# Pair-interaction stage: split-field slots, look-ahead schedule and diagonal pairs reworked

A Trainium2 kernel in raw Bass, reviewed for correctness before it was run.

## The reference

~~~python
import numpy as np
import jax
import jax.numpy as jnp
def _softmax(x, axis=-1):
    return jax.nn.softmax(x, axis=axis)
def _gelu(x):
    return jax.nn.gelu(x, approximate=True)
def _silu(x):
    return jax.nn.silu(x)
def _sigmoid(x):
    return jax.nn.sigmoid(x)
def _layernorm(x, axis=-1, eps=1e-05):
    m = jnp.mean(x, axis=axis, keepdims=True)
    v = jnp.var(x, axis=axis, keepdims=True)
    return (x - m) / jnp.sqrt(v + eps)
def _scatter_add(tgt, idx, src, axis=0):
    return tgt.at[idx].add(src)
def _segment_sum(src, seg, n):
    return jax.ops.segment_sum(src, seg, n)
kernel_name = 'mk_dlrm_tower_d1_rec_r8_fd3d3f'
def setup_inputs(seed: int=0):
    np.random.seed(seed)
    _w = jnp.asarray
    def _rec_inputs():
        import jax
        import jax.numpy as jnp
        _tk = jax.random.key(seed)
        dense_ctx = jax.random.normal(jax.random.fold_in(_tk, 190), (2048, 16), jnp.float32)
        ids = jnp.stack([jax.random.randint(jax.random.fold_in(_tk, 200 + f), (2048,), 0, v, jnp.int32) for f, v in enumerate([1000, 1000, 1250, 12500, 1250, 125000, 125000, 12500, 12500, 1250, 1000, 1250, 1250, 1250, 12500, 125000, 1250, 1250, 1250, 1000, 1000, 12500, 12500, 1000, 12500, 1000, 1250, 1250, 1250, 1250, 1250, 1250])], axis=1)
        tbl_0 = 0.05 * jax.random.normal(jax.random.fold_in(_tk, 500 + 0), (1000, 64), jnp.float32)
        tbl_1 = 0.05 * jax.random.normal(jax.random.fold_in(_tk, 500 + 1), (1000, 64), jnp.float32)
        tbl_2 = 0.05 * jax.random.normal(jax.random.fold_in(_tk, 500 + 2), (1250, 64), jnp.float32)
        tbl_3 = 0.05 * jax.random.normal(jax.random.fold_in(_tk, 500 + 3), (12500, 64), jnp.float32)
        tbl_4 = 0.05 * jax.random.normal(jax.random.fold_in(_tk, 500 + 4), (1250, 64), jnp.float32)
        tbl_5 = 0.05 * jax.random.normal(jax.random.fold_in(_tk, 500 + 5), (125000, 64), jnp.float32)
        tbl_6 = 0.05 * jax.random.normal(jax.random.fold_in(_tk, 500 + 6), (125000, 64), jnp.float32)
        tbl_7 = 0.05 * jax.random.normal(jax.random.fold_in(_tk, 500 + 7), (12500, 64), jnp.float32)
        tbl_8 = 0.05 * jax.random.normal(jax.random.fold_in(_tk, 500 + 8), (12500, 64), jnp.float32)
        tbl_9 = 0.05 * jax.random.normal(jax.random.fold_in(_tk, 500 + 9), (1250, 64), jnp.float32)
        tbl_10 = 0.05 * jax.random.normal(jax.random.fold_in(_tk, 500 + 10), (1000, 64), jnp.float32)
        tbl_11 = 0.05 * jax.random.normal(jax.random.fold_in(_tk, 500 + 11), (1250, 64), jnp.float32)
        tbl_12 = 0.05 * jax.random.normal(jax.random.fold_in(_tk, 500 + 12), (1250, 64), jnp.float32)
        tbl_13 = 0.05 * jax.random.normal(jax.random.fold_in(_tk, 500 + 13), (1250, 64), jnp.float32)
        tbl_14 = 0.05 * jax.random.normal(jax.random.fold_in(_tk, 500 + 14), (12500, 64), jnp.float32)
        tbl_15 = 0.05 * jax.random.normal(jax.random.fold_in(_tk, 500 + 15), (125000, 64), jnp.float32)
        tbl_16 = 0.05 * jax.random.normal(jax.random.fold_in(_tk, 500 + 16), (1250, 64), jnp.float32)
        tbl_17 = 0.05 * jax.random.normal(jax.random.fold_in(_tk, 500 + 17), (1250, 64), jnp.float32)
        tbl_18 = 0.05 * jax.random.normal(jax.random.fold_in(_tk, 500 + 18), (1250, 64), jnp.float32)
        tbl_19 = 0.05 * jax.random.normal(jax.random.fold_in(_tk, 500 + 19), (1000, 64), jnp.float32)
        tbl_20 = 0.05 * jax.random.normal(jax.random.fold_in(_tk, 500 + 20), (1000, 64), jnp.float32)
        tbl_21 = 0.05 * jax.random.normal(jax.random.fold_in(_tk, 500 + 21), (12500, 64), jnp.float32)
        tbl_22 = 0.05 * jax.random.normal(jax.random.fold_in(_tk, 500 + 22), (12500, 64), jnp.float32)
        tbl_23 = 0.05 * jax.random.normal(jax.random.fold_in(_tk, 500 + 23), (1000, 64), jnp.float32)
        tbl_24 = 0.05 * jax.random.normal(jax.random.fold_in(_tk, 500 + 24), (12500, 64), jnp.float32)
        tbl_25 = 0.05 * jax.random.normal(jax.random.fold_in(_tk, 500 + 25), (1000, 64), jnp.float32)
        tbl_26 = 0.05 * jax.random.normal(jax.random.fold_in(_tk, 500 + 26), (1250, 64), jnp.float32)
        tbl_27 = 0.05 * jax.random.normal(jax.random.fold_in(_tk, 500 + 27), (1250, 64), jnp.float32)
        tbl_28 = 0.05 * jax.random.normal(jax.random.fold_in(_tk, 500 + 28), (1250, 64), jnp.float32)
        tbl_29 = 0.05 * jax.random.normal(jax.random.fold_in(_tk, 500 + 29), (1250, 64), jnp.float32)
        tbl_30 = 0.05 * jax.random.normal(jax.random.fold_in(_tk, 500 + 30), (1250, 64), jnp.float32)
        tbl_31 = 0.05 * jax.random.normal(jax.random.fold_in(_tk, 500 + 31), (1250, 64), jnp.float32)
        _rk = jax.random.fold_in(_tk, 7)
        W_top1 = 0.0441942 * jax.random.normal(jax.random.fold_in(_tk, 801), (512, 512), jnp.float32)
        W_top2 = 0.0441942 * jax.random.normal(jax.random.fold_in(_tk, 802), (512, 256), jnp.float32)
        W_top3 = 0.0625 * jax.random.normal(jax.random.fold_in(_tk, 803), (256, 1), jnp.float32)
        b_top1 = jnp.zeros((512,), jnp.float32)
        b_top2 = jnp.zeros((256,), jnp.float32)
        return (dense_ctx, ids, tbl_0, tbl_1, tbl_2, tbl_3, tbl_4, tbl_5, tbl_6, tbl_7, tbl_8, tbl_9, tbl_10, tbl_11, tbl_12, tbl_13, tbl_14, tbl_15, tbl_16, tbl_17, tbl_18, tbl_19, tbl_20, tbl_21, tbl_22, tbl_23, tbl_24, tbl_25, tbl_26, tbl_27, tbl_28, tbl_29, tbl_30, tbl_31, W_top1, b_top1, W_top2, b_top2, W_top3)
    dense_ctx, ids, tbl_0, tbl_1, tbl_2, tbl_3, tbl_4, tbl_5, tbl_6, tbl_7, tbl_8, tbl_9, tbl_10, tbl_11, tbl_12, tbl_13, tbl_14, tbl_15, tbl_16, tbl_17, tbl_18, tbl_19, tbl_20, tbl_21, tbl_22, tbl_23, tbl_24, tbl_25, tbl_26, tbl_27, tbl_28, tbl_29, tbl_30, tbl_31, W_top1, b_top1, W_top2, b_top2, W_top3 = _rec_inputs()
    def _L0_rec_setup():
        import jax, jax.numpy as jnp
        import numpy as np
        B, F, E = (512, 32, 64)
        P = F * (F - 1) // 2
        key = jax.random.key(seed)
        k1, k2 = jax.random.split(key)
        x = jax.random.normal(k1, (B, F, E), dtype=jnp.float32)
        kernel = jax.random.normal(k2, (E, P, E), dtype=jnp.float32) * 0.05
        return {'x': x, 'kernel': kernel}
    _L0_rec_all = _L0_rec_setup()
    _L0_rec_in = {k: v for k, v in _L0_rec_all.items() if k in ('kernel',)}
    del _L0_rec_all
    return {'dense_ctx': dense_ctx, 'ids': ids, 'tbl_0': tbl_0, 'tbl_1': tbl_1, 'tbl_2': tbl_2, 'tbl_3': tbl_3, 'tbl_4': tbl_4, 'tbl_5': tbl_5, 'tbl_6': tbl_6, 'tbl_7': tbl_7, 'tbl_8': tbl_8, 'tbl_9': tbl_9, 'tbl_10': tbl_10, 'tbl_11': tbl_11, 'tbl_12': tbl_12, 'tbl_13': tbl_13, 'tbl_14': tbl_14, 'tbl_15': tbl_15, 'tbl_16': tbl_16, 'tbl_17': tbl_17, 'tbl_18': tbl_18, 'tbl_19': tbl_19, 'tbl_20': tbl_20, 'tbl_21': tbl_21, 'tbl_22': tbl_22, 'tbl_23': tbl_23, 'tbl_24': tbl_24, 'tbl_25': tbl_25, 'tbl_26': tbl_26, 'tbl_27': tbl_27, 'tbl_28': tbl_28, 'tbl_29': tbl_29, 'tbl_30': tbl_30, 'tbl_31': tbl_31, 'W_top1': W_top1, 'b_top1': b_top1, 'W_top2': W_top2, 'b_top2': b_top2, 'W_top3': W_top3, 'L0_rec_kernel': _L0_rec_in['kernel']}
def reference(dense_ctx, ids, tbl_0, tbl_1, tbl_2, tbl_3, tbl_4, tbl_5, tbl_6, tbl_7, tbl_8, tbl_9, tbl_10, tbl_11, tbl_12, tbl_13, tbl_14, tbl_15, tbl_16, tbl_17, tbl_18, tbl_19, tbl_20, tbl_21, tbl_22, tbl_23, tbl_24, tbl_25, tbl_26, tbl_27, tbl_28, tbl_29, tbl_30, tbl_31, W_top1, b_top1, W_top2, b_top2, W_top3, L0_rec_kernel):
    import jax
    import jax.numpy as jnp
    def _L0_rec_ref(x, kernel):
        import jax, jax.numpy as jnp
        import numpy as np
        B, F, E = (512, 32, 64)
        P = F * (F - 1) // 2
        nf = x.shape[1]
        row_idx, col_idx = np.triu_indices(nf, k=1)
        p = x[:, row_idx, :]
        q = x[:, col_idx, :]
        kp = jnp.einsum('bpe,fpe,bpf->bp', p, kernel, q)
        return kp
    e = jnp.stack([tbl_0[ids[:, 0]], tbl_1[ids[:, 1]], tbl_2[ids[:, 2]], tbl_3[ids[:, 3]], tbl_4[ids[:, 4]], tbl_5[ids[:, 5]], tbl_6[ids[:, 6]], tbl_7[ids[:, 7]], tbl_8[ids[:, 8]], tbl_9[ids[:, 9]], tbl_10[ids[:, 10]], tbl_11[ids[:, 11]], tbl_12[ids[:, 12]], tbl_13[ids[:, 13]], tbl_14[ids[:, 14]], tbl_15[ids[:, 15]], tbl_16[ids[:, 16]], tbl_17[ids[:, 17]], tbl_18[ids[:, 18]], tbl_19[ids[:, 19]], tbl_20[ids[:, 20]], tbl_21[ids[:, 21]], tbl_22[ids[:, 22]], tbl_23[ids[:, 23]], tbl_24[ids[:, 24]], tbl_25[ids[:, 25]], tbl_26[ids[:, 26]], tbl_27[ids[:, 27]], tbl_28[ids[:, 28]], tbl_29[ids[:, 29]], tbl_30[ids[:, 30]], tbl_31[ids[:, 31]]], axis=1)
    z = _L0_rec_ref(e, L0_rec_kernel)
    z = z.reshape(z.shape[0], -1)
    h = jnp.concatenate([z, dense_ctx], axis=1)
    h = jnp.maximum(h @ W_top1 + b_top1, 0.0)
    h = jnp.maximum(h @ W_top2 + b_top2, 0.0)
    y = h @ W_top3
    return y
_drawn_inputs = setup_inputs
def setup_inputs(seed=0):
    import zlib
    import numpy as np
    out = dict(_drawn_inputs(seed))
    spreads = {'b_top1': (0.0, 0.1), 'b_top2': (0.0, 0.1)}
    factors = {'tbl_0': 6.411,
     'tbl_1': 6.147,
     'tbl_2': 5.83,
     'tbl_3': 5.56,
     'tbl_4': 4.783,
     'tbl_5': 6.163,
     'tbl_6': 5.811,
     'tbl_7': 4.851,
     'tbl_8': 5.701,
     'tbl_9': 5.501,
     'tbl_10': 5.629,
     'tbl_11': 5.298,
     'tbl_12': 5.386,
     'tbl_13': 5.036,
     'tbl_14': 5.854,
     'tbl_15': 5.466,
     'tbl_16': 5.235,
     'tbl_17': 5.766,
     'tbl_18': 5.137,
     'tbl_19': 5.536,
     'tbl_20': 5.433,
     'tbl_21': 5.701,
     'tbl_22': 5.942,
     'tbl_23': 5.769,
     'tbl_24': 5.762,
     'tbl_25': 5.344,
     'tbl_26': 5.616,
     'tbl_27': 5.485,
     'tbl_28': 6.007,
     'tbl_29': 5.548,
     'tbl_30': 5.655,
     'tbl_31': 6.104}
    for name, (base, spread) in spreads.items():
        noise = np.random.default_rng([zlib.crc32(name.encode()), seed]).standard_normal(out[name].shape)
        drawn = base * np.exp(spread * noise) if base else spread * noise
        out[name] = jnp.asarray(drawn.astype(out[name].dtype))
    for name, factor in factors.items():
        out[name] = (out[name] * factor).astype(out[name].dtype)
    return out
~~~

## The kernel before

This version passed the check below.

~~~python
from contextlib import ExitStack
import concourse.bass as bass
from concourse import mybir
F32 = mybir.dt.float32
F32R = mybir.dt.float32r
I32 = mybir.dt.int32
ALU = mybir.AluOpType
ACT = mybir.ActivationFunctionType
P = 128
BATCH, FIELDS, E = 2048, 32, 64
PAIRS = FIELDS * (FIELDS - 1) // 2
DENSE, H1, H2 = 16, 512, 256
CHUNK = 512
CHUNKS = BATCH // CHUNK
SUBS = CHUNK // P
GROUPS = FIELDS // 2
ROW_SLOTS = 8
TWICE_SLOTS = 2
SPLIT_SLOTS = 4
PROD_SLOTS = 4
RAW_UNDER = 8
STAGE_SLOTS = GROUPS - 1 - RAW_UNDER
AHEAD = 5
DOUBLED_AHEAD = 2
EARLY_FIELDS = 10
DELAY = 2
FIRST_STAGES = [8, 10, 14, 18, 22, 26]
KT = H1 // P
OT = H1 // P
HT = H2 // P
SEL_ROWS = 32
LAST_ROWS = SEL_ROWS - DENSE // 4
def plan_units():
    units = []
    for g in range(1, GROUPS):
        if g % 2:
            units.append(("diag", g // 2))
        units += [("full", a, g) for a in range(g)]
    return units
UNITS = plan_units()
NU = len(UNITS)
UNIT_COLS = [3 * E if u[0] == "diag" else 4 * E for u in UNITS]
COL_OF = [sum(UNIT_COLS[:n]) for n in range(NU)]
KW_COLS = sum(UNIT_COLS)
STAGE_RATE = [0, 3, 3, 2, 1.3, .8, .4, .4]
STAGE_COLS = 8 * E
STAGES = -(-KW_COLS // STAGE_COLS)
UNIT_AT = {u: n for n, u in enumerate(UNITS)}
GROUP_OF = [2 * u[1] + 1 if u[0] == "diag" else u[2] for u in UNITS]
def sum_plan():
    return [(n, x) for n, u in enumerate(UNITS) for x in range(1 if u[0] == "diag" else 2)]
SUMS = sum_plan()
PER_TILE = 4 * SEL_ROWS // 2
def pairs_of(n, x):
    u = UNITS[n]
    if u[0] == "diag":
        return [(4 * u[1], 4 * u[1] + 1), (4 * u[1] + 2, 4 * u[1] + 3)]
    return [(2 * u[1], 2 * u[2] + x), (2 * u[1] + 1, 2 * u[2] + x)]
def last_unit_of(f):
    if f % FIELDS == 0:
        return -1
    return UNIT_AT[("diag", f // 4)] if f % 4 == 1 else UNIT_AT[("full", f // 2 - 1, f // 2)]
def plan_events():
    after = {}
    for f in range(AHEAD, FIELDS + AHEAD):
        free = last_unit_of(f - SPLIT_SLOTS)
        g = f // 2 - 1
        if f < EARLY_FIELDS:
            at = free
        elif f < FIELDS:
            at = UNIT_AT[("full", 0, g)] + (1 if f % 2 == 0 else g // 2)
        elif f < FIELDS + 2:
            at = UNIT_AT[("full", 0, GROUPS - 1)] + (3 if f % 2 == 0 else 7)
        else:
            at = NU - 1
        after.setdefault(at, []).append(f)
    events = []
    for n in range(NU):
        events += [("unit", n)] + [("prep", f) for f in after.get(n, [])]
    return events
EVENTS = plan_events()
def plan_vector_events():
    events = [e for e in EVENTS if e[0] == "unit"]
    for f in reversed(range(AHEAD, FIELDS + AHEAD)):
        at = [e for e in EVENTS[:EVENTS.index(("prep", f))] if e[0] == "unit"][-1][1]
        if f < FIELDS:
            at = max(at, min(at + DELAY, GROUP_OF.index(f // 2) - 2))
        elif f < FIELDS + 2:
            at += DELAY
        events.insert(events.index(("unit", at)) + 1, ("prep", f))
    return events
VECTOR_EVENTS = plan_vector_events()
def plan_sums_at():
    at, issued = [], 0
    for kind, n in EVENTS:
        ready = sum(s[0] <= n - 2 for s in SUMS) if kind == "unit" else 0
        todo = []
        while ready - issued >= 4:
            todo += range(issued, issued + 4)
            issued += 4
        if kind == "unit" and issued < sum(s[0] <= n - PROD_SLOTS + 1 for s in SUMS):
            todo += range(issued, ready)
            issued = ready
        at.append(todo)
    return at, list(range(issued, len(SUMS)))
SUMS_AT, SUMS_LEFT = plan_sums_at()
def stages_of(n):
    return -(-(COL_OF[n] + UNIT_COLS[n]) // STAGE_COLS)
def stage_target(n):
    last = [e for e in EVENTS[:EVENTS.index(("prep", 2 * RAW_UNDER))] if e[0] == "unit"][-1][1]
    at = [FIRST_STAGES[-1]]
    for m in range(last + 1):
        at.append(at[-1] + STAGE_RATE[min(GROUP_OF[m],len(STAGE_RATE)-1)])
    return min(STAGES, int(at[n + 1] if n < last else STAGES))
Z_LOADS = 5
MLP_LOADS = 2 + 4 + (CHUNKS - 1) * Z_LOADS
def tower_kernel(nc, ids, dense_t, k_units, w1, b1, w2, b2, w3, tables, y_out):
    ctx = ExitStack()
    with ctx:
        def sb(name, shape, dt=F32):
            return ctx.enter_context(nc.sbuf_tensor(name, shape, dt))
        def ps(name, shape):
            return ctx.enter_context(nc.psum_tensor(name, shape, F32))
        def sem(name):
            return ctx.enter_context(nc.semaphore(name))
        kw_at = -(-nc.sbuf_base // 32) * 32
        kw = sb("kw", [P, KW_COLS], F32R)
        x_pair_at = -(-nc.sbuf_base // 32) * 32
        x_pair = sb("x_pair", [P, GROUPS - 1, CHUNK])
        z_out = sb("z_out", [P, CHUNK])
        x_diag = sb("x_diag", [P, CHUNK])
        x_high = sb("x_high", [P, SPLIT_SLOTS, CHUNK], F32R)
        x_low = sb("x_low", [P, SPLIT_SLOTS, CHUNK], F32R)
        prod = sb("prod", [P, PROD_SLOTS, 2, CHUNK])
        rows = sb("rows", [P, ROW_SLOTS, SUBS, E])
        rows_twice = sb("rows_twice", [P, TWICE_SLOTS, SUBS, 2, E])
        idx = sb("idx", [P, 2, FIELDS // 2 * SUBS], I32)
        ident = sb("ident", [P, P])
        sel = sb("sel", [P, 2 * SEL_ROWS])
        b1_sb = sb("b1_sb", [P, OT])
        b2_sb = sb("b2_sb", [P, HT])
        w3_sb = sb("w3_sb", [P, HT])
        k_raw = nc.alloc_sbuf_tensor_at("k_raw", [P, STAGE_SLOTS, STAGE_COLS], F32,
                                        offset=x_pair_at + RAW_UNDER * CHUNK * 4)
        taken = [kw_at]
        def over_kw(name, shape):
            t = nc.alloc_sbuf_tensor_at(name, shape, F32, offset=taken[0])
            n = 4
            for d in shape[1:]:
                n *= d
            taken[0] += n
            return t
        z_in = over_kw("z_in", [P, CHUNKS, KT, CHUNK])
        w1_sb = over_kw("w1_sb", [P, KT, H1])
        w2_sb = over_kw("w2_sb", [P, OT, H2])
        units_under_loads = sum(4 * col < taken[0] - kw_at for col in COL_OF)
        h1_sb = over_kw("h1_sb", [P, OT, CHUNK])
        h2_sb = over_kw("h2_sb", [P, HT, CHUNK])
        y_sb = over_kw("y_sb", [1, BATCH])
        assert taken[0] - kw_at <= KW_COLS * 4
        z_dram = nc.dram_tensor("z_scratch", [CHUNKS, KT, P, CHUNK], F32, kind="Internal").ap()
        t_ps = [ps(f"t_ps{i}", [P, 2, CHUNK]) for i in range(2)]
        z_ps = [ps(f"z_ps{i}", [P, CHUNK]) for i in range(2)]
        xt_ps = [ps(f"xt_ps{i}", [P, CHUNK]) for i in range(2)]
        idx_landed = [sem(f"idx_landed{i}") for i in range(2)]
        rows_landed = [sem(f"rows_landed{i}") for i in range(ROW_SLOTS)]
        k_landed = [sem(f"k_landed{i}") for i in range(STAGE_SLOTS)]
        small_landed = sem("small_landed")
        zeros_set = sem("zeros_set")
        ident_set = sem("ident_set")
        sel_zeros_set = sem("sel_zeros_set")
        sel_set = sem("sel_set")
        field_turn = sem("field_turn")
        rows_doubled = sem("rows_doubled")
        xt_ready = sem("xt_ready")
        x_copied = sem("x_copied")
        x_ready = sem("x_ready")
        k_high = sem("k_high")
        k_ready = sem("k_ready")
        t_ready = sem("t_ready")
        prod_ready = sem("prod_ready")
        prod_used = sem("prod_used")
        z_copied = sem("z_copied")
        z_stored = sem("z_stored")
        mlp_landed = sem("mlp_landed")
        z_last_landed = sem("z_last_landed")
        h1_summed = sem("h1_summed")
        h1_ready = sem("h1_ready")
        h2_summed = sem("h2_summed")
        h2_ready = sem("h2_ready")
        y_summed = sem("y_summed")
        y_ready = sem("y_ready")
        y_stored = sem("y_stored")
        block = ctx.enter_context(nc.Block())
        @block.sync
        def _(sp):
            def load_idx(c, half):
                sp.dma_start(idx[:, half, :], ids[c, half]).then_inc(idx_landed[half], 16)
            for half in range(2):
                load_idx(0, half)
            for s in range(STAGES):
                slot = s % STAGE_SLOTS
                if s >= STAGE_SLOTS:
                    sp.wait_ge(k_ready, s - STAGE_SLOTS + 1)
                lo, hi = s * STAGE_COLS, min((s + 1) * STAGE_COLS, KW_COLS)
                for half in range(2):
                    sp.dma_start(k_raw[64 * half:64 * half + 64, slot, 0:hi - lo], k_units[:, lo:hi]).then_inc(k_landed[slot], 16)
                if s == 4:
                    sp.dma_start(b1_sb[:, :], b1).then_inc(small_landed, 16)
                    sp.dma_start(b2_sb[:, :], b2).then_inc(small_landed, 16)
                    sp.dma_start(w3_sb[:, :], w3).then_inc(small_landed, 16)
            def store_z(c, k):
                sp.wait_ge(z_copied, c * KT + k + 1)
                sp.dma_start(z_dram[c, k], z_out[:, :]).then_inc(z_stored, 16)
            def next_idx(c, half):
                sp.wait_ge(rows_doubled, c * FIELDS + (half + 1) * (FIELDS // 2))
                load_idx(c + 1, half)
            def load_z(c, landed):
                sp.dma_start(z_in[:, c, 0:KT - 1, :], z_dram[c, 0:KT - 1].rearrange("k p b -> p k b")
                             ).then_inc(landed, 16)
                for q in range(4):
                    own = slice(SEL_ROWS * q, SEL_ROWS * q + LAST_ROWS)
                    sp.dma_start(z_in[own, c, KT - 1, :], z_dram[c, KT - 1, own, :]).then_inc(landed, 16)
            with sp.Fori(0, CHUNKS - 1) as c:
                store_z(c, 0)
                next_idx(c, 0)
                store_z(c, 1)
                store_z(c, 2)
                next_idx(c, 1)
                store_z(c, 3)
            store_z(CHUNKS - 1, 0)
            next_idx(CHUNKS - 1, 0)
            store_z(CHUNKS - 1, 1)
            sp.wait_ge(t_ready, (CHUNKS - 1) * NU + units_under_loads)
            sp.wait_ge(z_stored, (CHUNKS - 1) * KT * 16)
            sp.dma_start(w1_sb[:, :, :], w1).then_inc(mlp_landed, 16)
            sp.dma_start(w2_sb[:, :, :], w2).then_inc(mlp_landed, 16)
            for q in range(4):
                sp.dma_start(z_in[SEL_ROWS * q + LAST_ROWS:SEL_ROWS * (q + 1), :, KT - 1, :],
                             dense_t[q * (DENSE // 4):(q + 1) * (DENSE // 4), :].rearrange("d (c b) -> d c b", c=CHUNKS)
                             ).then_inc(mlp_landed, 16)
            for c in range(CHUNKS - 1):
                load_z(c, mlp_landed)
            store_z(CHUNKS - 1, 2)
            store_z(CHUNKS - 1, 3)
            sp.wait_ge(z_stored, CHUNKS * KT * 16)
            load_z(CHUNKS - 1, z_last_landed)
            sp.wait_ge(y_ready, CHUNKS)
            sp.dma_start(y_out, y_sb[:, :]).then_inc(y_stored, 16)
            sp.wait_ge(y_stored, 16)
        @block.gpsimd
        def _(pool):
            nc.gpsimd.memset(ident[:, :], 0.0).then_inc(zeros_set, 1)
            pool.wait_ge(zeros_set, 1)
            nc.gpsimd.affine_select(out=ident[:, :], in_=ident[:, :], compare_op=ALU.not_equal, fill=1.0,
                                    base=0, pattern=[[-1, P]], channel_multiplier=1).then_inc(ident_set, 1)
            def gather(c, f, first):
                half, at = f // (FIELDS // 2), f % (FIELDS // 2)
                if at == 0:
                    pool.wait_ge(idx_landed[half], c * 16 + 16)
                if not first or f >= ROW_SLOTS:
                    pool.wait_ge(rows_doubled, c * FIELDS + f - ROW_SLOTS + 1)
                pool.sem_inc(field_turn, 1)
                for t in range(SUBS):
                    nc.gpsimd.indirect_dma_start(
                        out=rows[:, f % ROW_SLOTS, t, :], out_offset=None, in_=tables[f],
                        in_offset=bass.IndirectOffsetOnAxis(ap=idx[:, half, at * SUBS + t:at * SUBS + t + 1], axis=0),
                    ).then_inc(rows_landed[f % ROW_SLOTS], 16)
            for f in range(FIELDS):
                gather(0, f, True)
            with pool.Fori(1, CHUNKS) as c:
                for f in range(FIELDS):
                    gather(c, f, False)
            for f in range(AHEAD + DOUBLED_AHEAD):
                gather(CHUNKS, f, False)
        @block.scalar
        def _(act):
            def double_rows(c, f):
                gathers = (c * (FIELDS // ROW_SLOTS) + f // ROW_SLOTS + 1) * SUBS
                act.wait_ge(rows_landed[f % ROW_SLOTS], gathers * 16)
                nc.scalar.activation(rows_twice[:, f % TWICE_SLOTS, :, :, :],
                                     rows[:, f % ROW_SLOTS, :, None, :].to_broadcast([P, SUBS, 2, E]),
                                     ACT.Copy).then_inc(rows_doubled, 1)
            def split_high(s):
                act.wait_ge(k_landed[s % STAGE_SLOTS], 32 * (s // STAGE_SLOTS + 1))
                lo, hi = s * STAGE_COLS, min((s + 1) * STAGE_COLS, KW_COLS)
                nc.scalar.activation(kw[:, lo:hi], k_raw[:, s % STAGE_SLOTS, 0:hi - lo], ACT.Copy).then_inc(k_high, 1)
            def copy_field(c, f, first):
                act.wait_ge(xt_ready, c * FIELDS + f + 1)
                xt, g = xt_ps[f % 2], f % FIELDS // 2
                if f % 4 == 2:
                    if f >= AHEAD:
                        act.wait_ge(prod_ready, c * NU + UNIT_AT[("diag", f // 4 - 1)] + 1)
                    act.wait_ge(x_copied, c * FIELDS + f - 1)
                    nc.scalar.activation(x_diag[0:64, :], x_pair[0:64, g - 1, :], ACT.Copy)
                    nc.scalar.activation(x_diag[64:128, :], xt[64:128, :], ACT.Copy)
                side = slice(64, 128) if f % 2 else slice(0, 64)
                if first and f == 2 * RAW_UNDER:
                    act.wait_ge(k_ready, STAGES)
                if f >= FIELDS:
                    act.wait_ge(prod_ready, c * NU + UNIT_AT[("full", g, GROUPS - 1)] + 1)
                if f % FIELDS == 0:
                    nc.scalar.activation(x_pair[side, g, :], xt[side, :], ACT.Copy).then_inc(x_copied, 1)
                    return
                if g < GROUPS - 1:
                    nc.scalar.activation(x_pair[side, g, :], xt[side, :], ACT.Copy)
                if f >= AHEAD and (f - SPLIT_SLOTS) % FIELDS:
                    act.wait_ge(t_ready, c * NU + last_unit_of(f - SPLIT_SLOTS) + 1)
                nc.scalar.activation(x_high[:, f % SPLIT_SLOTS, :], xt[:, :], ACT.Copy).then_inc(x_copied, 1)
            def copy_z(c, k, first):
                last_sum = min((k + 1) * PER_TILE, len(SUMS)) - 1
                act.wait_ge(prod_used, c * NU + SUMS[last_sum][0] + 1)
                if not first or k >= 1:
                    act.wait_ge(z_stored, (c * KT + k) * 16)
                nc.scalar.activation(z_out[:, :], z_ps[k % 2][:, :], ACT.Copy).then_inc(z_copied, 1)
            def chunk(c, first):
                staged, issued, copied = FIRST_STAGES[-1], 0, 0
                for todo, (kind, n) in zip(SUMS_AT, EVENTS):
                    if kind == "unit":
                        while first and staged < stage_target(n):
                            split_high(staged)
                            staged += 1
                    else:
                        copy_field(c, n, first)
                        double_rows(c, n + DOUBLED_AHEAD)
                    if copied < (issued - 1) // PER_TILE:
                        copy_z(c, copied, first)
                        copied += 1
                    issued += len(todo)
                for k in range(copied, KT):
                    copy_z(c, k, first)
            def split_first(f):
                for s in range(FIRST_STAGES[f - 1] if f else 0, FIRST_STAGES[f]):
                    split_high(s)
            split_first(0)
            for f in range(DOUBLED_AHEAD):
                double_rows(0, f)
            for f in range(AHEAD):
                copy_field(0, f, True)
                split_first(f + 1)
                double_rows(0, f + DOUBLED_AHEAD)
            chunk(0, True)
            with act.Fori(1, CHUNKS) as c:
                chunk(c, False)
            def relu_1(n, first):
                for o in range(OT):
                    act.wait_ge(h1_summed, n * OT + o + 1)
                    if not first and o == 0:
                        act.wait_ge(h2_summed, n * HT)
                    nc.scalar.activation(h1_sb[:, o, :], t_ps[o // 2][:, o % 2, :], ACT.Relu,
                                         bias=b1_sb[:, o:o + 1]).then_inc(h1_ready, 1)
            def relu_2(n, first):
                for o in range(HT):
                    act.wait_ge(h2_summed, n * HT + o + 1)
                    if not first and o == 0:
                        act.wait_ge(y_summed, n)
                    nc.scalar.activation(h2_sb[:, o, :], z_ps[o][:, :], ACT.Relu,
                                         bias=b2_sb[:, o:o + 1]).then_inc(h2_ready, 1)
            act.wait_ge(small_landed, 48)
            relu_1(0, True)
            relu_2(0, True)
            with act.Fori(1, CHUNKS - 1) as n:
                relu_1(n, False)
                relu_2(n, False)
            relu_1(CHUNKS - 1, False)
            relu_2(CHUNKS - 1, False)
        @block.vector
        def _(dve):
            def split_low(s):
                lo, hi = s * STAGE_COLS, min((s + 1) * STAGE_COLS, KW_COLS)
                dve.wait_ge(k_high, s + 1)
                nc.vector.tensor_tensor(kw[64:128, lo:hi], k_raw[64:128, s % STAGE_SLOTS, 0:hi - lo],
                                        kw[64:128, lo:hi].bitcast(F32), ALU.subtract).then_inc(k_ready, 1)
            def low_part(c, f):
                dve.wait_ge(x_copied, c * FIELDS + f + 1)
                if f % FIELDS == 0:
                    dve.sem_inc(x_ready, 1)
                    return
                slot = f % SPLIT_SLOTS
                nc.vector.tensor_tensor(x_low[:, slot, :], xt_ps[f % 2][:, :], x_high[:, slot, :].bitcast(F32),
                                        ALU.subtract).then_inc(x_ready, 1)
            def multiply(c, n, first):
                dve.wait_ge(t_ready, c * NU + n + 1)
                if not first or n >= PROD_SLOTS:
                    dve.wait_ge(prod_used, c * NU + n - PROD_SLOTS + 1)
                if UNITS[n][0] == "diag":
                    nc.vector.tensor_tensor(prod[:, n % PROD_SLOTS, 0, :], t_ps[n % 2][:, 0, :], x_diag[:, :],
                                            ALU.mult).then_inc(prod_ready, 1)
                else:
                    x_i = x_pair[:, UNITS[n][1]:UNITS[n][1] + 1, :].to_broadcast([P, 2, CHUNK])
                    nc.vector.tensor_tensor(prod[:, n % PROD_SLOTS, :, :], t_ps[n % 2][:, :, :], x_i,
                                            ALU.mult).then_inc(prod_ready, 1)
            def chunk(c, first):
                staged = FIRST_STAGES[-1]
                for kind, n in VECTOR_EVENTS:
                    if kind == "unit":
                        while first and staged < stage_target(n):
                            split_low(staged)
                            staged += 1
                        multiply(c, n, first)
                    else:
                        low_part(c, n)
            nc.vector.memset(sel[:, :], 0.0).then_inc(sel_zeros_set, 1)
            dve.wait_ge(sel_zeros_set, 1)
            nc.vector.memset(sel[0:64, SEL_ROWS - 2:SEL_ROWS - 1], 1.0).then_inc(sel_set, 1)
            nc.vector.memset(sel[64:128, SEL_ROWS - 1:SEL_ROWS], 1.0).then_inc(sel_set, 1)
            for f in range(AHEAD):
                for s in range(FIRST_STAGES[f - 1] if f else 0, FIRST_STAGES[f]):
                    split_low(s)
                low_part(0, f)
            for s in range(FIRST_STAGES[AHEAD - 1], FIRST_STAGES[AHEAD]):
                split_low(s)
            chunk(0, True)
            with dve.Fori(1, CHUNKS) as c:
                chunk(c, False)
            with dve.Fori(0, CHUNKS) as n:
                dve.wait_ge(y_summed, n + 1)
                nc.vector.tensor_copy(y_sb[0:1, bass.ds(n * CHUNK, CHUNK)], xt_ps[0][0:1, :]).then_inc(y_ready, 1)
        @block.tensor
        def _(pe):
            def transpose(c, f, first):
                pe.wait_ge(rows_doubled, c * FIELDS + f + 1)
                if not first or f >= 2:
                    pe.wait_ge(x_ready, c * FIELDS + f - 1)
                for t in range(SUBS):
                    last = nc.tensor.transpose(xt_ps[f % 2][:, t * P:(t + 1) * P],
                                               rows_twice[:, f % TWICE_SLOTS, t, :, :].rearrange("p a e -> p (a e)"),
                                               ident[:, :])
                last.then_inc(xt_ready, 1)
            def contract(c, n, first):
                u = UNITS[n]
                if not first or n >= 2:
                    pe.wait_ge(prod_ready, c * NU + n - 1)
                if n == 0 or GROUP_OF[n] != GROUP_OF[n - 1]:
                    pe.wait_ge(x_ready, c * FIELDS + 2 * GROUP_OF[n] + 2)
                if first:
                    pe.wait_ge(k_ready, stages_of(n))
                for x in range(2):
                    diag = u[0] == "diag"
                    at = COL_OF[n] + (E if diag else P) * x
                    k_part = kw[:, at:at + P]
                    out = t_ps[n % 2][:, 0 if diag else x, :]
                    slot = (4 * u[1] + 1 + 2 * x if diag else 2 * u[2] + x) % SPLIT_SLOTS
                    nc.tensor.matmul(out, k_part, x_high[:, slot, :], start=not (diag and x), stop=False)
                    last = nc.tensor.matmul(out, k_part, x_low[:, slot, :], start=False, stop=not (diag and not x))
                last.then_inc(t_ready, 1)
            def sum_over_e(c, m, first):
                n, x = SUMS[m]
                k, q, r = m // PER_TILE, m % 4, m % PER_TILE // 4
                if m % PER_TILE == 0 and not (first and k < 2):
                    pe.wait_ge(z_copied, c * KT + k - 1)
                if x == 0:
                    pe.wait_ge(prod_ready, c * NU + n + 1)
                mm = nc.tensor.matmul(z_ps[k % 2][SEL_ROWS * q:SEL_ROWS * (q + 1), :],
                                      sel[:, SEL_ROWS - 2 - 2 * r:2 * SEL_ROWS - 2 - 2 * r], prod[:, n % PROD_SLOTS, x, :],
                                      start=r == 0, stop=m + 4 >= len(SUMS) or r == PER_TILE // 4 - 1)
                if m == len(SUMS) - 1 or SUMS[m + 1][0] != n:
                    mm.then_inc(prod_used, 1)
            def chunk(c, first):
                for todo, (kind, n) in zip(SUMS_AT, EVENTS):
                    if kind == "unit":
                        contract(c, n, first)
                    else:
                        transpose(c, n, first)
                    for m in todo:
                        sum_over_e(c, m, first)
                for m in SUMS_LEFT:
                    sum_over_e(c, m, first)
            pe.wait_ge(ident_set, 1)
            pe.wait_ge(sel_set, 2)
            for f in range(AHEAD):
                transpose(0, f, True)
            chunk(0, True)
            with pe.Fori(1, CHUNKS) as c:
                chunk(c, False)
            def layer_1(n, first):
                for o in range(OT):
                    if not first:
                        pe.wait_ge(h1_ready, (n - 1) * OT + o + 1)
                    for k in range(KT):
                        last = nc.tensor.matmul(t_ps[o // 2][:, o % 2, :], w1_sb[:, k, o * P:(o + 1) * P],
                                                z_in[:, n, k, :], start=k == 0, stop=k == KT - 1)
                    last.then_inc(h1_summed, 1)
            def layer_2(n, first):
                pe.wait_ge(h1_ready, (n + 1) * OT)
                for o in range(HT):
                    if not first:
                        pe.wait_ge(h2_ready, (n - 1) * HT + o + 1)
                    for k in range(OT):
                        last = nc.tensor.matmul(z_ps[o][:, :], w2_sb[:, k, o * P:(o + 1) * P], h1_sb[:, k, :],
                                                start=k == 0, stop=k == OT - 1)
                    last.then_inc(h2_summed, 1)
            def layer_3(n, first):
                pe.wait_ge(h2_ready, (n + 1) * HT)
                if not first:
                    pe.wait_ge(y_ready, n)
                for k in range(HT):
                    last = nc.tensor.matmul(xt_ps[0][0:1, :], w3_sb[:, k:k + 1], h2_sb[:, k, :],
                                            start=k == 0, stop=k == HT - 1)
                last.then_inc(y_summed, 1)
            pe.wait_ge(mlp_landed, 16 * MLP_LOADS)
            pe.wait_ge(z_copied, CHUNKS * KT)
            pe.wait_ge(x_ready, CHUNKS * FIELDS + AHEAD)
            pe.wait_ge(small_landed, 48)
            layer_1(0, True)
            layer_1(1, False)
            layer_2(0, True)
            layer_3(0, True)
            with pe.Fori(2, CHUNKS - 1) as n:
                layer_1(n, False)
                layer_2(n - 1, False)
                layer_3(n - 1, False)
            pe.wait_ge(z_last_landed, 16 * Z_LOADS)
            layer_1(CHUNKS - 1, False)
            for n in range(CHUNKS - 2, CHUNKS):
                layer_2(n, False)
                layer_3(n, False)
def kernel(**inputs):
    import numpy as np
    import concourse.bacc as bacc
    from concourse.bass_utils import run_bass_kernel_spmd
    ids = np.asarray(inputs["ids"])
    by_chunk = ids.reshape(CHUNKS, SUBS, P, 2, FIELDS // 2).transpose(0, 3, 2, 4, 1)
    by_chunk = by_chunk.reshape(CHUNKS, 2, P, FIELDS // 2 * SUBS)
    by_chunk = np.concatenate([by_chunk, by_chunk[:1]], axis=0)
    pair_at = {}
    for n, (i, j) in enumerate(zip(*np.triu_indices(FIELDS, k=1))):
        pair_at[int(i), int(j)] = n
    k = np.asarray(inputs["L0_rec_kernel"])
    parts, zeros = [], np.zeros((E, E), k.dtype)
    for n, u in enumerate(UNITS):
        if u[0] == "diag":
            first, second = (k[:, pair_at[pair]] for pair in pairs_of(n, 0))
            parts += [first, zeros, second]
        else:
            parts += [k[:, pair_at[pair]] for x in range(2) for pair in pairs_of(n, x)]
    w1 = np.asarray(inputs["W_top1"])
    order = np.zeros((KT, 4, SEL_ROWS), np.int64)
    for m, (n, x) in enumerate(SUMS):
        for y, pair in enumerate(pairs_of(n, x)):
            order[m // PER_TILE, m % 4, 2 * (m % PER_TILE // 4) + y] = pair_at[pair]
    order[KT - 1, :, LAST_ROWS:] = PAIRS + np.arange(DENSE).reshape(4, DENSE // 4)
    def tiles(a, n):
        return np.ascontiguousarray(a.reshape(n, P, -1).transpose(1, 0, 2))
    arrays = {
        "ids": by_chunk,
        "dense_t": np.asarray(inputs["dense_ctx"]).T,
        "k_units": np.concatenate(parts, axis=1),
        "w1": tiles(w1[order.reshape(-1)], KT),
        "b1": np.asarray(inputs["b_top1"]).reshape(OT, P).T,
        "w2": tiles(np.asarray(inputs["W_top2"]), OT),
        "b2": np.asarray(inputs["b_top2"]).reshape(HT, P).T,
        "w3": np.asarray(inputs["W_top3"]).reshape(HT, P).T,
    }
    arrays |= {f"tbl_{f}": np.asarray(inputs[f"tbl_{f}"]) for f in range(FIELDS)}
    arrays = {name: np.ascontiguousarray(a) for name, a in arrays.items()}
    nc = bacc.Bacc("TRN2", target_bir_lowering=False, num_devices=1)
    ap = {name: nc.dram_tensor(f"{name}_dram", a.shape, mybir.dt.from_np(a.dtype), kind="ExternalInput").ap()
          for name, a in arrays.items()}
    y = nc.dram_tensor("y_dram", (1, BATCH), F32, kind="ExternalOutput").ap()
    tower_kernel(nc, ap["ids"], ap["dense_t"], ap["k_units"], ap["w1"], ap["b1"], ap["w2"], ap["b2"], ap["w3"],
                 [ap[f"tbl_{f}"] for f in range(FIELDS)], y)
    r = run_bass_kernel_spmd(nc, [{f"{name}_dram": a for name, a in arrays.items()}], core_ids=[0])
    return r.results[0]["y_dram"].reshape(BATCH, 1)
~~~

## The change

The change removes the `x_diag` staging tile and its two ScalarE copies per pair of groups. The second diagonal kernel block is stored transposed, so a diagonal unit can multiply directly by halves already in `x_pair`, with field 31 parked in the idle upper half of `z_out`. The freed space pays for half of a fifth high/low split slot, assigned by a hand-made table `SLOT_OF`. With the extra slot, six fields are prepared ahead of each chunk and the next chunk's first fields are spread over the last group's units, so TensorE should wait less at chunk boundaries.

~~~diff
--- before.py
+++ after.py
@@ -15,17 +15,18 @@
 SUBS = CHUNK // P
 GROUPS = FIELDS // 2
 ROW_SLOTS = 8
 TWICE_SLOTS = 2
-SPLIT_SLOTS = 4
+SPLIT_SLOTS = 5
 PROD_SLOTS = 4
 RAW_UNDER = 8
 STAGE_SLOTS = GROUPS - 1 - RAW_UNDER
-AHEAD = 5
+AHEAD = 6
 DOUBLED_AHEAD = 2
 EARLY_FIELDS = 10
+NEXT_AT = [3, 5, 8, 10, 12, 14]
 DELAY = 2
-FIRST_STAGES = [8, 10, 14, 18, 22, 26]
+FIRST_STAGES = [8, 10, 14, 18, 22, 24, 26]
 KT = H1 // P
 OT = H1 // P
 HT = H2 // P
 SEL_ROWS = 32
@@ -55,25 +56,31 @@
     u = UNITS[n]
     if u[0] == "diag":
         return [(4 * u[1], 4 * u[1] + 1), (4 * u[1] + 2, 4 * u[1] + 3)]
     return [(2 * u[1], 2 * u[2] + x), (2 * u[1] + 1, 2 * u[2] + x)]
+def plan_slots():
+    slots = [None, 1, 2, 4]
+    for g in range(2, GROUPS):
+        slots += {3: (1, 2), 4: (4, 0), 5: (3, 1), 6: (2, 4)}.get(g, (1, 2) if g % 2 == 0 and g > 2 else (0, 3))
+    return slots
+SLOT_OF = plan_slots()
 def last_unit_of(f):
-    if f % FIELDS == 0:
-        return -1
     return UNIT_AT[("diag", f // 4)] if f % 4 == 1 else UNIT_AT[("full", f // 2 - 1, f // 2)]
+def slot_free_after(f):
+    for before in range(f - 1, max(0, f - FIELDS), -1):
+        if SLOT_OF[before % FIELDS] == SLOT_OF[f % FIELDS]:
+            return last_unit_of(before) if before < FIELDS else None
+    return None
 def plan_events():
-    after = {}
+    after, at = {}, 0
     for f in range(AHEAD, FIELDS + AHEAD):
-        free = last_unit_of(f - SPLIT_SLOTS)
         g = f // 2 - 1
         if f < EARLY_FIELDS:
-            at = free
+            at = max(at, slot_free_after(f))
         elif f < FIELDS:
             at = UNIT_AT[("full", 0, g)] + (1 if f % 2 == 0 else g // 2)
-        elif f < FIELDS + 2:
-            at = UNIT_AT[("full", 0, GROUPS - 1)] + (3 if f % 2 == 0 else 7)
         else:
-            at = NU - 1
+            at = UNIT_AT[("full", 0, GROUPS - 1)] + NEXT_AT[f - FIELDS]
         after.setdefault(at, []).append(f)
     events = []
     for n in range(NU):
         events += [("unit", n)] + [("prep", f) for f in after.get(n, [])]
@@ -84,9 +91,9 @@
     for f in reversed(range(AHEAD, FIELDS + AHEAD)):
         at = [e for e in EVENTS[:EVENTS.index(("prep", f))] if e[0] == "unit"][-1][1]
         if f < FIELDS:
             at = max(at, min(at + DELAY, GROUP_OF.index(f // 2) - 2))
-        elif f < FIELDS + 2:
+        elif f < FIELDS + 4:
             at += DELAY
         events.insert(events.index(("unit", at)) + 1, ("prep", f))
     return events
 VECTOR_EVENTS = plan_vector_events()
@@ -127,9 +134,8 @@
         kw = sb("kw", [P, KW_COLS], F32R)
         x_pair_at = -(-nc.sbuf_base // 32) * 32
         x_pair = sb("x_pair", [P, GROUPS - 1, CHUNK])
         z_out = sb("z_out", [P, CHUNK])
-        x_diag = sb("x_diag", [P, CHUNK])
         x_high = sb("x_high", [P, SPLIT_SLOTS, CHUNK], F32R)
         x_low = sb("x_low", [P, SPLIT_SLOTS, CHUNK], F32R)
         prod = sb("prod", [P, PROD_SLOTS, 2, CHUNK])
         rows = sb("rows", [P, ROW_SLOTS, SUBS, E])
@@ -287,14 +293,8 @@
                 nc.scalar.activation(kw[:, lo:hi], k_raw[:, s % STAGE_SLOTS, 0:hi - lo], ACT.Copy).then_inc(k_high, 1)
             def copy_field(c, f, first):
                 act.wait_ge(xt_ready, c * FIELDS + f + 1)
                 xt, g = xt_ps[f % 2], f % FIELDS // 2
-                if f % 4 == 2:
-                    if f >= AHEAD:
-                        act.wait_ge(prod_ready, c * NU + UNIT_AT[("diag", f // 4 - 1)] + 1)
-                    act.wait_ge(x_copied, c * FIELDS + f - 1)
-                    nc.scalar.activation(x_diag[0:64, :], x_pair[0:64, g - 1, :], ACT.Copy)
-                    nc.scalar.activation(x_diag[64:128, :], xt[64:128, :], ACT.Copy)
                 side = slice(64, 128) if f % 2 else slice(0, 64)
                 if first and f == 2 * RAW_UNDER:
                     act.wait_ge(k_ready, STAGES)
                 if f >= FIELDS:
@@ -303,19 +303,23 @@
                     nc.scalar.activation(x_pair[side, g, :], xt[side, :], ACT.Copy).then_inc(x_copied, 1)
                     return
                 if g < GROUPS - 1:
                     nc.scalar.activation(x_pair[side, g, :], xt[side, :], ACT.Copy)
-                if f >= AHEAD and (f - SPLIT_SLOTS) % FIELDS:
-                    act.wait_ge(t_ready, c * NU + last_unit_of(f - SPLIT_SLOTS) + 1)
-                nc.scalar.activation(x_high[:, f % SPLIT_SLOTS, :], xt[:, :], ACT.Copy).then_inc(x_copied, 1)
+                elif f == FIELDS - 1:
+                    act.wait_ge(z_stored, (c * KT + KT - 1) * 16)
+                    nc.scalar.activation(z_out[side, :], xt[side, :], ACT.Copy)
+                if f >= AHEAD and slot_free_after(f) is not None:
+                    act.wait_ge(t_ready, c * NU + slot_free_after(f) + 1)
+                nc.scalar.activation(x_high[:, SLOT_OF[f % FIELDS], :], xt[:, :], ACT.Copy).then_inc(x_copied, 1)
             def copy_z(c, k, first):
                 last_sum = min((k + 1) * PER_TILE, len(SUMS)) - 1
                 act.wait_ge(prod_used, c * NU + SUMS[last_sum][0] + 1)
                 if not first or k >= 1:
                     act.wait_ge(z_stored, (c * KT + k) * 16)
                 nc.scalar.activation(z_out[:, :], z_ps[k % 2][:, :], ACT.Copy).then_inc(z_copied, 1)
             def chunk(c, first):
                 staged, issued, copied = FIRST_STAGES[-1], 0, 0
+                assert SUMS[(KT - 1) * PER_TILE - 1][0] + 3 < [e for e in EVENTS[:EVENTS.index(("prep", FIELDS - 1))] if e[0] == "unit"][-1][1]
                 for todo, (kind, n) in zip(SUMS_AT, EVENTS):
                     if kind == "unit":
                         while first and staged < stage_target(n):
                             split_high(staged)
@@ -375,18 +379,22 @@
                 dve.wait_ge(x_copied, c * FIELDS + f + 1)
                 if f % FIELDS == 0:
                     dve.sem_inc(x_ready, 1)
                     return
-                slot = f % SPLIT_SLOTS
+                slot = SLOT_OF[f % FIELDS]
                 nc.vector.tensor_tensor(x_low[:, slot, :], xt_ps[f % 2][:, :], x_high[:, slot, :].bitcast(F32),
                                         ALU.subtract).then_inc(x_ready, 1)
             def multiply(c, n, first):
                 dve.wait_ge(t_ready, c * NU + n + 1)
                 if not first or n >= PROD_SLOTS:
                     dve.wait_ge(prod_used, c * NU + n - PROD_SLOTS + 1)
                 if UNITS[n][0] == "diag":
-                    nc.vector.tensor_tensor(prod[:, n % PROD_SLOTS, 0, :], t_ps[n % 2][:, 0, :], x_diag[:, :],
-                                            ALU.mult).then_inc(prod_ready, 1)
+                    h = UNITS[n][1]
+                    x_odd = x_pair[64:128, 2 * h + 1, :] if 2 * h + 1 < GROUPS - 1 else z_out[64:128, :]
+                    nc.vector.tensor_tensor(prod[0:64, n % PROD_SLOTS, 0, :], t_ps[n % 2][0:64, 0, :],
+                                            x_pair[0:64, 2 * h, :], ALU.mult)
+                    nc.vector.tensor_tensor(prod[64:128, n % PROD_SLOTS, 0, :], t_ps[n % 2][64:128, 0, :],
+                                            x_odd, ALU.mult).then_inc(prod_ready, 1)
                 else:
                     x_i = x_pair[:, UNITS[n][1]:UNITS[n][1] + 1, :].to_broadcast([P, 2, CHUNK])
                     nc.vector.tensor_tensor(prod[:, n % PROD_SLOTS, :, :], t_ps[n % 2][:, :, :], x_i,
                                             ALU.mult).then_inc(prod_ready, 1)
@@ -439,9 +447,9 @@
                     diag = u[0] == "diag"
                     at = COL_OF[n] + (E if diag else P) * x
                     k_part = kw[:, at:at + P]
                     out = t_ps[n % 2][:, 0 if diag else x, :]
-                    slot = (4 * u[1] + 1 + 2 * x if diag else 2 * u[2] + x) % SPLIT_SLOTS
+                    slot = SLOT_OF[4 * u[1] + 1 + x if diag else 2 * u[2] + x]
                     nc.tensor.matmul(out, k_part, x_high[:, slot, :], start=not (diag and x), stop=False)
                     last = nc.tensor.matmul(out, k_part, x_low[:, slot, :], start=False, stop=not (diag and not x))
                 last.then_inc(t_ready, 1)
             def sum_over_e(c, m, first):
@@ -530,9 +538,9 @@
     parts, zeros = [], np.zeros((E, E), k.dtype)
     for n, u in enumerate(UNITS):
         if u[0] == "diag":
             first, second = (k[:, pair_at[pair]] for pair in pairs_of(n, 0))
-            parts += [first, zeros, second]
+            parts += [first, zeros, second.T]
         else:
             parts += [k[:, pair_at[pair]] for x in range(2) for pair in pairs_of(n, x)]
     w1 = np.asarray(inputs["W_top1"])
     order = np.zeros((KT, 4, SEL_ROWS), np.int64)
~~~

## The check

The check is the build for the chip, then a run in the instruction-level simulator with its race detector on. The run must end, and the outputs must be finite and agree with the reference within bounds. The ways it can end:

A. it passes
B. a data race: two accesses to the same memory (SBUF, PSUM or DRAM) that nothing orders, a PSUM bank conflict among them
C. a semaphore race: a wait that different increments can meet, or an increment or clear that is not ordered with a wait and can change what the wait sees
D. deadlock or hang: instructions wait on each other for ever, whether the build finds the cycle, the simulator stops, or the run times out
E. NaN or inf turns up in an output or on the way
F. wrong values: finite, but they differ from the reference by more than the check allows
G. a read of memory that was never written or still holds another tile's data, or an access out of bounds
H. the build refuses the kernel: no space, an operand or instruction that the hardware rules do not allow, or a check of the builder such as low-precision accumulation
I. the chip stops the program with an error

## The review, before the run

**Schedule order across engines (least trusted).** PE and ScalarE walk `EVENTS`; DVE walks `VECTOR_EVENTS`, which delays `low_part`. The early part of both lists changed, so it is traced here.

The units are 0 `diag 0`, 1 `full(0,1)`, 2 `full(0,2)`, 3 `full(1,2)`, 4 `diag 1`. The first slots are fields 1..5 → 1, 2, 4, 0, 3 and fields 6..9 → 1, 2, 4, 0.

`at = max(at, slot_free_after(f))` gives:
- f=6: slot 1, last held by field 1, free after unit 0.
- f=7: slot 2, held by field 2, free after unit 1.
- f=8: slot 4, held by field 3, free after unit 1.
- f=9: slot 0, held by field 4, free after unit 3.

PE therefore runs unit 0, T6, unit 1, T7, T8, unit 2, unit 3, T9.

For DVE, `at = max(at, min(at + DELAY, GROUP_OF.index(f // 2) - 2))` at f=6 is max(0, min(2, 4-2)) = 2. At f=7 it is max(1, min(3, 2)) = 2. DVE therefore runs multiply 0, 1, 2, then low 6, low 7.

T8 reuses `xt_ps[0]` and executes `pe.wait_ge(x_ready, c * FIELDS + f - 1)`, which is 7 in chunk 0. The prologue's `low_part` for fields 0..5 gives 6, and the seventh increment is `low_part(0, 6)`. DVE reaches that only after `multiply(0, 2)`, which waits for `t_ready` 3. That increment comes from `contract(0, 2)`, which PE issues after T8.

PE waits for DVE and DVE waits for PE. ScalarE then stops in `copy_field(0, 8)` on `xt_ready` 9, so it cannot break the cycle.

The old plan was safe. Field 8 was placed after unit 3, while low 6 ran after unit 2. T7, before unit 2, needed only low 5, which ran after unit 0. The new plan moves field 8 two units earlier on PE but still lets DVE delay field 6 past unit 2.

**Chunk tail.** Fields 32..37 sit after units 116, 118, 121, 123, 125 and 127. Field 36 waits for `t_ready` of unit 127, although its event follows unit 125. PE's unit 127 needs only `prod_ready` through unit 125, which DVE does before low 35 and low 36. No cycle there.

**Split slots.** From f=10 to f=31, every `slot_free_after` lies before the event's unit (for example f=21 frees at 40 and runs at 45). Fields 33..37 take slots 1, 2, 4, 0, 3, last used by fields 28, 29, 13, 30, 31. `x_low` is ordered through `x_copied`.

**`z_out` as home of field 31.** `SUMS[191]` belongs to unit 99, so the new assert holds (102 < 105). `copy_z(c, 2)` precedes field 31 on ScalarE. The wait `(c * KT + KT - 1) * 16` covers three stores. `copy_z(c, 3)` waits for `prod_used` of unit 127, after diagonal unit 112 has read. In the last chunk SP delays `store_z(3, 2)` behind `units_under_loads` = 46 units, well before field 31 is needed.

**`x_pair` reuse.** Fields 32..37 wait for `full(g, GROUPS - 1)`. Later groups follow PE's `prod_ready` waits in the next chunk.

**Stages.** `FIRST_STAGES` has AHEAD + 1 = 7 entries, and both splitters walk 0..26 identically. All 63 stages are done at unit 26, before field 16 overwrites `k_raw`.

**Algebra.** `second.T` with field 4h+2 moving and field 4h+3 multiplying gives the same bilinear form. Halves and slots agree with `SLOT_OF[4 * u[1] + 1 + x ...]`. Precision is unchanged.

**Space and operands.** The net growth is 2 KiB, for about 212,300 bytes per partition. The Trainium skill's page "SBUF — State Buffer" puts usable space near 208 KiB (212,992), so this is tight but fits. The half-partition multiplies start all operands on the same partition.

**Races.** No unordered pair was found before the stall. The first diagonal multiply has no increment, but the second follows it on the same engine, as `x_pair` and `x_high` already do on ScalarE.

Chances: A 3%, B 2%, C 0.5%, D 91%, E 0.3%, F 1%, G 0.5%, H 1.5%, I 0.2%.

Forecast: D

## The result

The version deadlocked.

~~~text
DeadlockException: Deadlock detected!
simulate(): machine quiescent with 37 timeline(s) still parked — deadlock:
  core 0 I-1548: parked on SemWait { wait: SyncWait { sync_type: semaphore, id: 124, ant_name: Some("xt_ready"), wait_mode: sem_ge_imm, wait_value: Some(9), wait_reg: None }, receive_overhead_ns: 8 }
  core 0 I-1550: parked on DeviceAcquire { device: Engine { engine: Activation, component: WAIT_STAGE }, role: OTHER, parts: DeviceParts { mask: 65535, mode: 0 } }
  core 0 I-1552: parked on DeviceAcquire { device: Engine { engine: Activation, component: WAIT_STAGE }, role: OTHER, parts: DeviceParts { mask: 65535, mode: 0 } }
  core 0 I-1554: parked on DeviceAcquire { device: Engine { engine: Activation, component: WAIT_STAGE }, role: OTHER, parts: DeviceParts { mask: 65535, mode: 0 } }
  core 0 I-1556: parked on DeviceAcquire { device: Engine { engine: Activation, component: WAIT_STAGE }, role: OTHER, parts: DeviceParts { mask: 65535, mode: 0 } }
  core 0 I-1558: parked on DeviceAcquire { device: Engine { engine: Activation, component: WAIT_STAGE }, role: OTHER, parts: DeviceParts { mask: 65535, mode: 0 } }
  core 0 I-1560: parked on DeviceAcquire { device: Engine { engine: Activation, component: WAIT_STAGE }, role: OTHER, parts: DeviceParts { mask: 65535, mode: 0 } }
  core 0 I-1562: parked on DeviceAcquire { device: Engine { engine: Activation, component: WAIT_STAGE }, role: OTHER, parts: DeviceParts { mask: 65535, mode: 0 } }
  core 0 I-1564: parked on DeviceAcquire { device: Engine { engine: Activation, component: WAIT_STAGE }, role: OTHER, parts: DeviceParts { mask: 65535, mode: 0 } }
  core 0 I-1572: parked on DeviceAcquire { device: Engine { engine: Activation, component: ISSUE_QUEUE }, role: OTHER, parts: DeviceParts { mask: 65535, mode: 0 } }
  core 0 I-175: parked on SemWait { wait: SyncWait { sync_type: semaphore, id: 128, ant_name: Some("k_ready"), wait_mode: sem_ge_imm, wait_value: Some(33), wait_reg: None }, receive_overhead_ns: 0 }
  core 0 I-2334: parked on SemWait { wait: SyncWait { sync_type: semaphore, id: 127, ant_name: Some("k_high"), wait_mode: sem_ge_imm, wait_value: Some(33), wait_reg: None }, receive_overhead_ns: 7 }
  core 0 I-2336: parked on DeviceAcquire { device: Engine { engine: DVE, component: WAIT_STAGE }, role: OTHER, parts: DeviceParts { mask: 65535, mode: 0 } }
  core 0 I-2338: parked on DeviceAcquire { device: Engine { engine: DVE, component: WAIT_STAGE }, role: OTHER, parts: DeviceParts { mask: 65535, mode: 0 } }
  core
~~~

## The repair

A later version passed the same check. Against the failing version:

~~~diff
--- before.py
+++ after.py
@@ -87,14 +87,17 @@
     return events
 EVENTS = plan_events()
 def plan_vector_events():
+    at, unit = {}, 0
+    for kind, n in EVENTS:
+        if kind == "unit":
+            unit = n
+        else:
+            at[n] = unit
     events = [e for e in EVENTS if e[0] == "unit"]
-    for f in reversed(range(AHEAD, FIELDS + AHEAD)):
-        at = [e for e in EVENTS[:EVENTS.index(("prep", f))] if e[0] == "unit"][-1][1]
-        if f < FIELDS:
-            at = max(at, min(at + DELAY, GROUP_OF.index(f // 2) - 2))
-        elif f < FIELDS + 4:
-            at += DELAY
-        events.insert(events.index(("unit", at)) + 1, ("prep", f))
+    for f in reversed(at):
+        group_starts = GROUP_OF.index(f // 2) if f < FIELDS else NU
+        late = max(at[f], min(at[f] + DELAY, group_starts - 2, at.get(f + 2, NU)))
+        events.insert(events.index(("unit", late)) + 1, ("prep", f))
     return events
 VECTOR_EVENTS = plan_vector_events()
 def plan_sums_at():
~~~

## Why

**The lines.** The cycle comes from two plans that no longer agree. PE and ScalarE follow `EVENTS`. DVE follows `VECTOR_EVENTS`, where a field's `low_part` is delayed by `at = max(at, min(at + DELAY, GROUP_OF.index(f // 2) - 2))`. The change moved early fields forward in `EVENTS` with `at = max(at, slot_free_after(f))` but left that delay in place for them.

**Code order at the start of chunk 0.**
- The slots put field 6 after unit 0, fields 7 and 8 after unit 1, and field 9 after unit 3.
- PE: contract 1, transpose 7, transpose 8, contract 2.
- ScalarE: `copy_field` 6, the stage splits of unit 1, `copy_field` 7, `copy_field` 8, the stage splits of unit 2.
- DVE: the splits of unit 1, multiply 1, the splits of unit 2, multiply 2, low 6, low 7. For field 6 the delay gives max(0, min(2, 4 - 2)) = 2.

**Stages.** With rate 3 and 26 stages split up front, `stage_target` is 29, 32 and 35 for units 0, 1 and 2. Stage 32 is therefore the first one split at unit 2, on both engines.

**The cycle that the tool shows.**
- Transpose 8 reuses `xt_ps[0]` and waits for `x_ready` 7. The prologue supplies 6. The seventh increment is low 6.
- Low 6 stands on DVE behind `split_low(32)`, which waits for `k_high` 33. The message shows that wait.
- The 33rd `k_high` is `split_high(32)`, which stands on ScalarE behind `copy_field(0, 8)`. That call waits for `xt_ready` 9, also in the message.
- The ninth `xt_ready` is transpose 8.

SP's wait for `k_ready` 33 is a consequence. With `STAGE_SLOTS` 7 it is the load of stage 39 waiting for stage 32 to be split. PE's own wait is not in the part of the message that is printed. It is read from the code.

**A second cycle lies behind the first.** If DVE got past the stages, multiply 2 would wait for `t_ready` 3. Contract 2, which gives it, stands behind transpose 8 on PE. This cycle needs no kernel staging and would close in later chunks too, so faster staging alone would not cure the fault (not run).

**Why the earlier version ran.** There field 8 was placed after unit 3, and low 6 ran after unit 2. Transpose 8 was then behind contract 2, and DVE could reach low 6.

**The repair.** The working term is `at.get(f + 2, NU)` inside `late`. Field f + 2 is the next user of the same `xt_ps` bank, so low f may not be placed later than the unit after which that transpose is issued. For field 6 it gives max(0, min(2, 2, 1)) = 1. Low 6 then runs after multiply 1 and before stage 32. In chunk 0 multiply 1 itself waits only for contract 1, which precedes transpose 8, and `copy_field` 6 and the stage splits of unit 1 precede `copy_field` 8. Both cycles open. This cures the order, and no check is weakened.

**What else it changes.** Building the `at` dictionary in one walk is bookkeeping. By the formulas, only one other field moves on DVE. Field 36 goes from after unit 125 to after unit 126, because the delay now reaches it, capped by `group_starts - 2` with `group_starts` equal to `NU`. Fields 32 to 35 stay after units 118, 120, 123 and 125. None of this bears on the stall at field 8.

**Not settled.** The failing run never reached the chunk tail, so it says nothing about field 36's old place there. A reading of the waits finds no cycle in it (not run).

## On a chip

It would hang on a chip too: three engines' in-order streams wait on semaphores whose increments stand behind those same waits. This rests on the code and on the Trainium skill's "Debugging Trainium Hangs", which names unsatisfiable semaphore waits as a cause of hangs; no chip run is shown.

## The review in hindsight

The letter and the cause were right. The deciding step was to write the orders side by side, with low 6 after unit 2 on DVE and transpose 8 before unit 2 on PE, and to count `x_ready` as 6 against 7. The predicted ScalarE stop on `xt_ready` 9 is in the tool's message.

One detail was missing. The review wrote "DVE reaches that only after `multiply(0, 2)`, which waits for `t_ready` 3." That order is right, but DVE stops earlier, in `split_low(32)` on `k_high` 33. The loop `while first and staged < stage_target(n)` runs before `multiply`, and `stage_target(2)` is 35 against 32 stages done. ScalarE is therefore a member of the cycle that was hit, not merely an engine that "cannot break the cycle". The cycle described is real but lies behind that one.

## What to carry to other kernels

When two engines follow separately built schedules, recheck every delay in one after moving events in the other. For each reused bank, the work that frees it must stand on its engine before anything that needs, directly or through another engine, the reuse itself or what the reusing engine issues after it. Bound the delay by the position of the next user of that bank, as the repair does with field f + 2. Count the other work in the same streams as well, such as the kernel-stage splits here, because it can close another cycle first.
